# A change to a kernel

A Trainium2 kernel in raw Bass. Each change is traced through the code before it is run; then its result is given, and at the end why.

## The inputs

From the reference program:

~~~python
kernel_name = 'mk_adj_resnorm_d1_adj_r2_4fe635'
_drawn_inputs = setup_inputs
def setup_inputs(seed: int=0):
    np.random.seed(seed)
    _w = jnp.asarray
    def _rec_inputs():
        import jax
        import jax.numpy as jnp
        _gk = jax.random.key(seed)
        x = 7.22e-05 + 1 * jax.random.normal(jax.random.fold_in(_gk, 1), (32, 256, 256), jnp.float32)
        _a = jax.random.bernoulli(jax.random.fold_in(_gk, 2), 0.0625, (32, 256, 256))
        _a = jnp.logical_or(_a, jnp.swapaxes(_a, -1, -2))
        _a = jnp.logical_or(_a, jnp.eye(256, dtype=bool))
        _af = _a.astype(jnp.float32)
        _af = _af * jax.random.uniform(jax.random.fold_in(_gk, 3), (32, 256, 256), jnp.float32, 0.05, 1)
        adj = _af
        return (x, adj)
    x, adj = _rec_inputs()
    def _L0_gnn_setup():
        import jax, jax.numpy as jnp
        import numpy as np
        EMBED_DIM = 256
        NUM_HEADS = 8
        HEAD_DIM = EMBED_DIM // NUM_HEADS
        SCALE = HEAD_DIM ** (-0.5)
        B, S = (16, 512)
        key = jax.random.key(seed)
        ks = jax.random.split(key, 12)
        init = lambda k, shape: jax.random.normal(k, shape, dtype=jnp.float32) * EMBED_DIM ** (-0.5)
        return {'x': jax.random.normal(ks[0], (B, S, EMBED_DIM), dtype=jnp.float32), 'adj_matrix': jax.random.uniform(ks[1], (B, S, S), dtype=jnp.float32), 'bond_matrix': jax.random.uniform(ks[2], (B, S, S), dtype=jnp.float32), 'Wq': init(ks[3], (EMBED_DIM, EMBED_DIM)), 'bq': jnp.zeros((EMBED_DIM,), jnp.float32), 'Wk': init(ks[4], (EMBED_DIM, EMBED_DIM)), 'bk': jnp.zeros((EMBED_DIM,), jnp.float32), 'Wv': init(ks[5], (EMBED_DIM, EMBED_DIM)), 'bv': jnp.zeros((EMBED_DIM,), jnp.float32), 'Wo': init(ks[6], (EMBED_DIM, EMBED_DIM)), 'bo': jnp.zeros((EMBED_DIM,), jnp.float32), 'seq_len': S}
    _L0_gnn_all = _L0_gnn_setup()
    _L0_gnn_in = {k: v for k, v in _L0_gnn_all.items() if k in ('Wq', 'bq', 'Wk', 'bk', 'Wv', 'bv', 'Wo', 'bo')}
    del _L0_gnn_all
    return {'x': x, 'adj': adj, 'L0_gnn_Wq': _L0_gnn_in['Wq'], 'L0_gnn_bq': _L0_gnn_in['bq'], 'L0_gnn_Wk': _L0_gnn_in['Wk'], 'L0_gnn_bk': _L0_gnn_in['bk'], 'L0_gnn_Wv': _L0_gnn_in['Wv'], 'L0_gnn_bv': _L0_gnn_in['bv'], 'L0_gnn_Wo': _L0_gnn_in['Wo'], 'L0_gnn_bo': _L0_gnn_in['bo']}
def setup_inputs(seed=0):
    import zlib
    import numpy as np
    out = dict(_drawn_inputs(seed))
    spreads = {'L0_gnn_bq': (0.0, 0.457),
     'L0_gnn_bk': (0.0, 0.57),
     'L0_gnn_bv': (0.0, 0.1),
     'L0_gnn_bo': (0.0, 0.1)}
    factors = {}
    for name, (base, spread) in spreads.items():
        noise = np.random.default_rng([zlib.crc32(name.encode()), seed]).standard_normal(out[name].shape)
        drawn = base * np.exp(spread * noise) if base else spread * noise
        out[name] = jnp.asarray(drawn.astype(out[name].dtype))
    for name, factor in factors.items():
        out[name] = (out[name] * factor).astype(out[name].dtype)
    return out
~~~

## The kernel

This version passes the check below. Lines that stand in the diff are not repeated here, as marked.

~~~python
from contextlib import ExitStack
import concourse.bass as bass
from concourse import mybir
from concourse.alu_op_type import AluOpType as ALU
ACT = mybir.ActivationFunctionType
F32 = mybir.dt.float32
F32R = mybir.dt.float32r
P = 128
B, S, E = 32, 256, 256
H, D = 8, 32
T = S // P
J = P // D
PAIRS = B // 2
LOW = 64
ROWS = LOW + H
EPS = 1e-5
LOWEST = -3.4028234e38
# ... lines 18 to 29 stand in the diff
        def sb(name, shape, dt=F32):
            return ctx.enter_context(nc.sbuf_tensor(name, shape, dt))
        def bank(name):
            return ctx.enter_context(nc.psum_tensor(name, [P, 512], F32))
        def sem(name):
            return ctx.enter_context(nc.semaphore(name))
        xt = sb("xt", [P, T, 2 * S])
        xt_parts = sb("xt_parts", [P, 2, 2, T, 2 * S], F32R)
        xr = sb("xr", [P, 2, 2, T, E])
        adj_rows = sb("adj_rows", [P, 2, 2, T, S])
        adj_cols = sb("adj_cols", [P, 2, 2, T, S])
        w_parts = sb("w_parts", [P, 2, 4, T, E], F32R)
        b_q, b_k, b_v = (sb(f"b_{n}", [P, T]) for n in "qkv")
        b_o = sb("b_o", [1, E])
        bias = sb("bias", [P, E])
        whole = sb("whole", [P, 2, 512])
        parts = sb("parts", [P, 4, T * 512], F32R)
        stack = sb("stack", [P, 2, 2, J, T * 512], F32R)
# ... lines 48 to 60 stand in the diff
        scale = sb("scale", [P, 4, T])
        result = sb("result", [P, 2, T, E])
        ident = sb("ident", [P, P])
        ones = sb("ones", [P, P])
        w_whole = probs[:, 4:8, :].rearrange("p w (t e) -> p w t e", t=T)
        draft = probs[0:ROWS, 0:2, :].rearrange("p a (b k) -> p (a b) k", k=P)
        row_bank = [bank(f"row_bank{n}") for n in range(2)]
        col_bank = [bank(f"col_bank{n}") for n in range(COLUMN_BANKS)]
        ctx_bank = bank("ctx_bank")
        proj_bank = bank("proj_bank")
        out_bank = bank("out_bank")
        weights_in = sem("weights_in")
        x_in, adj_in, adj_t_in, stored = (
            [sem(f"{name}{n}") for n in range(2)] for name in ("x_in", "adj_in", "adj_t_in", "stored"))
        xt_in, xt_high, xt_low = sem("xt_in"), sem("xt_high"), sem("xt_low")
        w_high, w_cut = sem("w_high"), sem("w_cut")
        stacked = [[[sem(f"stacked{n}_{w}_{j}") for j in range(J)] for w in "kq"] for n in range(2)]
        cleared, drafted, constants = sem("cleared"), sem("drafted"), sem("constants")
        picked = sem("picked")
        bias_made, bias_ready = sem("bias_made"), sem("bias_ready")
        kq_made, kq_high, kq_low = sem("kq_made"), sem("kq_high"), sem("kq_low")
        v_made, v_ready = sem("v_made"), sem("v_ready")
        rows_made, rows_used = sem("rows_made"), sem("rows_used")
        top_high, top_cut, top_turned, shift_ready = (
            sem("top_high"), sem("top_cut"), sem("top_turned"), sem("shift_ready"))
        cols_made, masked, shifted, probs_ready = (
            sem("cols_made"), sem("masked"), sem("shifted"), sem("probs_ready"))
        folded_ready = sem("folded_ready")
        ctx_made, logs_ready, inverted, ctx_ready = sem("ctx_made"), sem("logs_ready"), sem("inverted"), sem("ctx_ready")
        ctx_high, ctx_low = sem("ctx_high"), sem("ctx_low")
        out_made, y_ready, stats_ready, mean_ready = (
            sem("out_made"), sem("y_ready"), sem("stats_ready"), sem("mean_ready"))
        var_added, sd_inverted, scale_ready = sem("var_added"), sem("sd_inverted"), sem("scale_ready")
        passed_dve, passed_pool = sem("passed_dve"), sem("passed_pool")
        x_ready, result_ready = sem("x_ready"), sem("result_ready")
        def flat(tile):
            return tile.rearrange("p a b c -> p (a b c)")
        out_d = out.rearrange("b (t p) e -> b p t e", p=P)
        def wait(eng, what, value):
            if not isinstance(value, int) or value > 0:
                eng.wait_ge(what, value)
# ... lines 102 to 107 stand in the diff
        def run_steps(eng, step):
            for g in range(-4, FIRST):
                step(g, g)
            with eng.Fori(0, LOOPS) as u:
# ... lines 112 to 118 stand in the diff
            return {
                "rows": loop or 0 <= g + 1 < B,
# ... lines 121 to 129 stand in the diff
        def nth(pair, kp):
            return pair // 2 if isinstance(pair, int) else turn[-1] + kp // 2
        block = ctx.enter_context(nc.Block())
        @block.sync
        def _(sp):
            for n, dram in enumerate((wk, wq, wv, wo)):
                sp.dma_start(w_whole[:, n], dram).then_inc(weights_in, 16)
            for tile, dram in ((b_q, bq), (b_k, bk), (b_v, bv), (b_o, bo)):
                sp.dma_start(tile[:], dram).then_inc(weights_in, 16)
            sp.dma_start(xt[:].rearrange("p t s -> p (t s)"), x_t[0]).then_inc(xt_in, 16)
            def step(g, k):
                if k % 2 == 0 or not todo(g, k)["kq"]:
                    return
                pair, kp = half(g, k, 3), (k + 3) // 2
                if not isinstance(g, int) or g + 5 < 2 * PAIRS:
                    wait(sp, xt_low, 2 * pair + 2)
                    sp.dma_start(xt[:].rearrange("p t s -> p (t s)"), x_t[pair + 1]).then_inc(xt_in, 16)
                for which in range(2):
                    wait(sp, kq_low, 4 * pair + 2 * which + 2)
                    for j in range(J):
                        wait(sp, cols_made, 8 * g + 2 * j + 2)
                        for group in range(J):
                            part = group % 2 if which == 0 else group // 2
                            sp.dma_start(stack[D * group:D * (group + 1), kp % 2, which, j, :].bitcast(F32),
                                         parts[D * j:D * (j + 1), 2 * which + part, :].bitcast(F32)
                                         ).then_inc(stacked[kp % 2][which][j], 16)
            run_steps(sp, step)
        @block.tensor
        def _(pe):
            def rows(n, kn, o):
                if o % T == 0:
                    for which in range(2):
                        pe.wait_ge(stacked[(kn // 2) % 2][which][o // T],
                                   nth(half(n, kn, -(kn % 2)), kn // 2) * (J * 16) + J * 16)
                wait(pe, rows_used, 8 * n + o - 1)
                q, key = head(kn // 2, 1, o, kn % 2), head(kn // 2, 0, o, kn % 2)
                for t in range(T):
                    last = nc.tensor.matmul(row_bank[o % 2][:, t * S:(t + 1) * S], q[:, t * P:(t + 1) * P], key,
# ... lines 168 to 249 stand in the diff
            for f in range(T):
                last = nc.tensor.matmul(out_bank[:, 0:E], b_v[:, f:f + 1].to_broadcast([P, P]), w_whole[:, 3, f, :],
                                        start=False, stop=(f == T - 1))
            last.then_inc(bias_made, 1)
            pe.wait_ge(bias_ready, 1)
            pe.wait_ge(picked, 1)
            pe.wait_ge(w_cut, 1)
            def step(g, k):
                do = todo(g, k)
                for o in range(H):
                    if do["rows"]:
# ... lines 261 to 283 stand in the diff
            def reduce_rows(n, kn, o):
                if o == 0:
                    dve.wait_ge(adj_in[(kn // 2) % 2], nth(half(n, kn, -(kn % 2)), kn // 2) * 16 + 16)
                dve.wait_ge(rows_made, 8 * n + o + 1)
                stand_apart(dve, passed_dve)
                for t in range(T):
                    tile = row_bank[o % 2][:, t * S:(t + 1) * S]
                    last = nc.vector.tensor_tensor_reduce(
                        tile, tile, adj_rows[:, (kn // 2) % 2, kn % 2, t, :], 1.0, LOWEST, ALU.mult, ALU.max,
                        top[:, kn % 2, t, o:o + 1])
                last.then_inc(rows_used, 1)
            def cut_tops(n, kn):
                dve.wait_ge(rows_used, 8 * n + 8)
                high, low = cut_top[:, kn % 2, :, 0:H], cut_top[:, kn % 2, :, LOW:ROWS]
                nc.vector.tensor_scalar(high, top[:, kn % 2], -1.0, None, ALU.mult).then_inc(top_high, 1)
                dve.wait_ge(top_high, n + 1)
                nc.vector.scalar_tensor_tensor(low, top[:, kn % 2], -1.0, high.bitcast(F32),
                                               ALU.mult, ALU.subtract).then_inc(top_cut, 1)
            def mask_cols(g, k, o):
# ... lines 303 to 309 stand in the diff
                dve.wait_ge(inverted, 2 * g + half_ + 1)
                wait(dve, ctx_low, 2 * g + half_ - 1)
                nc.vector.tensor_tensor(context[:, half_, :], ctx_bank[:, 0:S], inverse[:],
                                        ALU.mult).then_inc(ctx_ready, 1)
            def add_residual(g, k):
                dve.wait_ge(out_made, g + 1)
                dve.wait_ge(x_ready, g + 1)
                wait(dve, result_ready, g)
                nc.vector.tensor_tensor(y[:].rearrange("p t e -> p (t e)"), out_bank[:],
                                        xr[:, (k // 2) % 2, k % 2].rearrange("p t e -> p (t e)"),
                                        ALU.add).then_inc(y_ready, 1)
            def row_stats(g):
                dve.wait_ge(y_ready, g + 1)
                for t in range(T):
                    last = nc.vector.bn_stats(stats[:, t, :], y[:, t, :])
                last.then_inc(stats_ready, 1)
            def aggregate(g):
                dve.wait_ge(stats_ready, g + 1)
                wait(dve, scale_ready, g)
                stand_apart(dve, passed_dve)
                for t in range(T):
                    last = nc.vector.bn_aggr(mean_var[:, t, :], stats[:, t, :])
                last.then_inc(mean_ready, 1)
            nc.vector.memset(cut_top[:].bitcast(F32), 0.0)
            nc.vector.memset(scale[:, 1, :], -0.5)
            nc.vector.memset(ones[:], 1.0).then_inc(cleared, 1)
            dve.wait_ge(cleared, 1)
            dve.wait_ge(drafted, 3)
            nc.vector.tensor_copy(pick[:], draft).then_inc(picked, 1)
            dve.wait_ge(weights_in, 8 * 16)
            high = w_parts[:, 0].rearrange("p w t e -> p (w t e)")
            whole_w = probs[:, 4:8, :].rearrange("p w e -> p (w e)")
            nc.vector.tensor_copy(high, whole_w).then_inc(w_high, 1)
            dve.wait_ge(w_high, 1)
            nc.vector.tensor_tensor(w_parts[:, 1].rearrange("p w t e -> p (w t e)"), whole_w, high.bitcast(F32),
                                    ALU.subtract).then_inc(w_cut, 1)
            dve.wait_ge(bias_made, 1)
            nc.vector.tensor_copy(bias[:], out_bank[:, 0:E]).then_inc(bias_ready, 1)
            def step(g, k):
                do = todo(g, k)
                for o in range(H):
                    if do["rows"]:
                        reduce_rows(g + 1, k + 1, o)
                        if o == H - 1:
                            cut_tops(g + 1, k + 1)
                    if do["cols"]:
                        mask_cols(g, k, o)
                    if do["before"]:
                        if o == 1:
                            scale_context(g - 1, 0)
# ... lines 360 to 371 stand in the diff
            def load_masks(pair, kp):
                wait(act, masked, 16 * (pair - 1))
                act.dma_start(flat(adj_rows[:, kp % 2]), adj[pair]).then_inc(adj_in[kp % 2], 16)
                act.dma_start(flat(adj_cols[:, kp % 2]), adj_t[pair]).then_inc(adj_t_in[kp % 2], 16)
            def load_x(pair, kp):
                wait(act, y_ready, 2 * (pair - 1))
                act.dma_start(flat(xr[:, kp % 2]), x[pair]).then_inc(x_in[kp % 2], 16)
            def exp(g, k, o):
# ... lines 380 to 386 stand in the diff
                wait(act, ctx_ready, 2 * g + half_)
# ... lines 388 to 405 stand in the diff
                if c % 2 == 0:
                    last = pair - 1
                    for j in range(J):
                        wait(act, stacked[(kp - 1) % 2][c // 2][j], nth(last, kp - 1) * (J * 16) + J * 16
                             if not isinstance(pair, int) or pair > 0 else 0)
                b = (b_k if c < 2 else b_q)[:, c % 2:c % 2 + 1]
# ... lines 412 to 420 stand in the diff
                for t in range(T):
                    last = nc.scalar.activation(result[:, k % 2, t, :], y[:, t, :], ACT.Identity,
                                                bias=scale[:, 3, t:t + 1], scale=scale[:, 2, t:t + 1])
                last.then_inc(result_ready, 1)
            def store(g, k):
                act.wait_ge(result_ready, g + 1)
                act.dma_start(out_d[g], result[:, k % 2]).then_inc(stored[k % 2], 16)
            for n in range(2):
                act.sem_inc(stored[n], 16)
            nc.scalar.preload_act_table_set("natural_log_exp_and_others")
            act.wait_ge(weights_in, 8 * 16)
            act.wait_ge(picked, 1)
            act.wait_ge(w_cut, 1)
            def step(g, k):
# ... lines 435 to 465 stand in the diff
        @block.gpsimd
        def _(pool):
            def low_kq(pair, kp, c):
                pool.wait_ge(kq_high, 4 * pair + c + 1)
                cut = slice((c % 2) * 512, (c % 2 + 1) * 512)
                nc.gpsimd.tensor_tensor(parts[:, 2 * (c // 2) + 1, cut], whole[:, c % 2, :],
                                        parts[:, 2 * (c // 2), cut].bitcast(F32),
                                        ALU.subtract).then_inc(kq_low, 1)
            def low_x(pair, kp, t):
# ... lines 475 to 484 stand in the diff
                nc.gpsimd.tensor_tensor(folded[:, 2 * i:2 * i + 2, :], probs[:, 2 * i:2 * i + 2, 0:S],
                                        probs[:, 2 * i:2 * i + 2, S:2 * S], ALU.add).then_inc(folded_ready, 1)
            def add_bias(pair, kp, b):
                if b == 0:
                    pool.wait_ge(x_in[kp % 2], nth(pair, kp) * 16 + 16)
                tile = xr[:, kp % 2, b]
                nc.gpsimd.tensor_tensor(tile, tile, bias[:].unsqueeze(1).to_broadcast([P, T, E]),
                                        ALU.add).then_inc(x_ready, 1)
            def make_scale(g):
                pool.wait_ge(mean_ready, g + 1)
                wait(pool, result_ready, g)
                stand_apart(pool, passed_pool)
                nc.gpsimd.tensor_scalar(scale[:, 0, :], mean_var[:, :, 1], EPS, 1.0, ALU.add,
                                        ALU.mult).then_inc(var_added, 1)
                pool.wait_ge(var_added, g + 1)
                nc.gpsimd.tensor_tensor(scale[:, 2, :], scale[:, 0, :], scale[:, 1, :],
                                        ALU.pow).then_inc(sd_inverted, 1)
                pool.wait_ge(sd_inverted, 2 * g + 1)
                nc.gpsimd.tensor_tensor(scale[:, 3, :], mean_var[:, :, 0], scale[:, 2, :],
                                        ALU.mult).then_inc(sd_inverted, 1)
                pool.wait_ge(sd_inverted, 2 * g + 2)
                stand_apart(pool, passed_pool)
                nc.gpsimd.tensor_scalar(scale[:, 3, :], scale[:, 3, :], -1.0, 0.0, ALU.mult,
                                        ALU.add).then_inc(scale_ready, 1)
            nc.gpsimd.memset(ident[:], 0.0)
            nc.gpsimd.memset(draft, 0.0).then_inc(drafted, 1)
            pool.wait_ge(drafted, 1)
            nc.gpsimd.affine_select(out=ident[:], in_=ident[:], compare_op=ALU.not_equal, fill=1.0, base=0,
                                    pattern=[[-1, P]], channel_multiplier=1)
            nc.gpsimd.affine_select(out=draft, in_=draft, compare_op=ALU.not_equal, fill=1.0, base=0,
                                    pattern=[[-1, H], [0, P]], channel_multiplier=1).then_inc(drafted, 1)
            pool.wait_ge(drafted, 2)
            nc.gpsimd.affine_select(out=draft, in_=draft, compare_op=ALU.not_equal, fill=1.0, base=-LOW,
                                    pattern=[[-1, H], [0, P]], channel_multiplier=1).then_inc(drafted, 1)
            pool.wait_ge(cleared, 1)
            pool.wait_ge(drafted, 3)
            pool.memset(folded[:, 0, 0:1], 0.0).then_inc(constants, 1)
            pool.wait_ge(bias_ready, 1)
            def step(g, k):
                do = todo(g, k)
                for o in range(H):
                    if do["before"] and o == 0:
                        fold(g - 1, 3)
# ... lines 528 to 542 stand in the diff
    import concourse.bacc as bacc
    from concourse.bass_utils import run_bass_kernel_spmd
    def rows_in(w):
        return np.ascontiguousarray(w.transpose().reshape(T, P, -1).transpose(1, 0, 2))
    def by_tile(w):
        return w.reshape(J, T, D, -1).transpose(1, 0, 2, 3).reshape(w.shape)
    def pairs(a, order):
        a = a.reshape(PAIRS, 2, T, P, -1).transpose((0, 3, 1, 2, 4) if order == "b t" else (0, 3, 2, 1, 4))
        return np.ascontiguousarray(a.reshape(PAIRS, P, -1))
    x, adj = np.asarray(x), np.asarray(adj)
    wq, wk, wv, wo = (np.asarray(w) for w in (L0_gnn_Wq, L0_gnn_Wk, L0_gnn_Wv, L0_gnn_Wo))
    bq, bk, bv, bo = (np.asarray(b) for b in (L0_gnn_bq, L0_gnn_bk, L0_gnn_bv, L0_gnn_bo))
    data = {
        "x": pairs(x, "b t"),
        "x_t": pairs(x.transpose(0, 2, 1), "t b"),
        "adj": pairs(adj, "b t"),
        "adj_t": pairs(adj.transpose(0, 2, 1), "b t"),
        "wq": rows_in(by_tile(wq)),
        "wk": rows_in(by_tile(wk)),
        "wv": rows_in(wv),
        "wo": rows_in(wo),
        "bq": np.ascontiguousarray(by_tile(bq).reshape(T, P).transpose()),
        "bk": np.ascontiguousarray(by_tile(bk).reshape(T, P).transpose()),
        "bv": np.ascontiguousarray(bv.reshape(T, P).transpose()),
        "bo": bo.reshape(1, E),
    }
    nc = bacc.Bacc("TRN2", target_bir_lowering=False, num_devices=1)
    args = [nc.dram_tensor(f"in_{n}", a.shape, F32, kind="ExternalInput").ap() for n, a in data.items()]
    out = nc.dram_tensor("out", (B, S, E), F32, kind="ExternalOutput").ap()
    build(nc, *args, out)
    r = run_bass_kernel_spmd(nc, [{f"in_{n}": a for n, a in data.items()}], core_ids=[0])
    return r.results[0]["out"]
~~~

## The check

Each version is built for the chip and then run in the instruction-level simulator with its race detector on. The run must end, and the outputs must be finite and agree with the reference within bounds. A version can fail by a data race, a semaphore race, a deadlock, NaN or inf, wrong values, a read of memory that it has not written, or a refusal by the build. The simulator fills memory that was never written with NaN and refuses most reads of bytes that still belong to an earlier tile. The race detector takes semaphore waits and drains, with what follows from them, as order. Queue order serves between TensorE's matmuls and transposes, except in the row-tile case below; on another engine it does not order a compute instruction's write after an earlier compute instruction's read, whatever the distance. It also counts as data races, when nothing orders them, two engines on one PSUM bank and 32-partition quadrant, reads included; two matmuls from different row tiles of one tiling mode into one bank and quadrant; and two Pool instructions in which different Q7 cores both read or both write the same 16 partitions, the cores being counted from each operand's start partition. A wait on an engine's compute instruction covers its earlier compute instructions. Most reads of SBUF or PSUM bytes last written under another tensor's name are refused, padding included.

## Change 1, to the kernel above

~~~diff
--- before.py
+++ after.py
@@ -18,12 +18,13 @@
 BODY = 4
 FIRST = 3
 LOOPS = 6
-KQ_SLOTS = {(0, 6): 0, (1, 1): 1, (1, 4): 2, (1, 6): 3}
-V_SLOTS = {(0, 1): 0, (0, 4): 1}
-X_SLOTS = {(0, 2): 0, (0, 3): 1}
+KQ_SLOTS = {(0, 4): (0, 0), (0, 5): (0, 1), (0, 7): (1, 0), (1, 0): (1, 1),
+            (1, 2): (2, 0), (1, 3): (2, 1), (1, 5): (3, 0), (1, 6): (3, 1)}
+KQ_CUT_SLOTS = {(0, 6): 0, (1, 1): 1, (1, 4): 2, (1, 7): 3}
+OUT_SLOTS = {(0, 3): 0, (0, 4): 1, (1, 4): 0, (1, 5): 1}
+X_SLOTS = {(0, 0): 0, (0, 1): 1}
 TERMS = [(a, b, t) for a, b in ((0, 0), (0, 1), (1, 0)) for t in range(T)]
 COLUMN_BANKS = 3
-BANK_AGE = {0: 2, 1: 2, 2: 5}
 def build(nc, x, x_t, adj, adj_t, wq, wk, wv, wo, bq, bk, bv, bo, out):
     ctx = ExitStack()
     with ctx:
@@ -48,13 +49,13 @@
         v = sb("v", [P, 2, 2, T, E])
         top = sb("top", [P, 2, T, H])
         cut_top = sb("cut_top", [P, 2, T, ROWS], F32R)
-        shift = sb("shift", [ROWS, S], F32R)
+        shift = sb("shift", [ROWS, 2, S], F32R)
         pick = sb("pick", [ROWS, H, P], F32R)
         probs = sb("probs", [P, H, T * S])
         folded = sb("folded", [P, H, S])
         inverse = sb("inverse", [P, S])
         context = sb("context", [P, 2, S])
-        ctx_parts = sb("ctx_parts", [P, 2, 2, S], F32R)
+        ctx_parts = sb("ctx_parts", [P, 2, 2, 2, S], F32R)
         y = sb("y", [P, T, E])
         stats = sb("stats", [P, T, 6])
         mean_var = sb("mean_var", [P, T, 2])
@@ -102,6 +103,10 @@
         def head(pair, which, o, b):
             j, t = o // T, o % T
             return stack[:, pair % 2, which, j, t * 512 + b * S:t * 512 + (b + 1) * S]
+        def turned(k, o):
+            return (k - FIRST) % BODY * H + o
+        def col(k, o):
+            return col_bank[turned(k, o) % COLUMN_BANKS]
         def stand_apart(eng, passed):
             eng.sem_inc(passed, 1)
         turn = []
@@ -112,7 +117,7 @@
                 turn.append(u)
                 for k in range(FIRST, FIRST + BODY):
                     step(u * BODY + k, k)
-            for g in range(FIRST + LOOPS * BODY, B + 2):
+            for g in range(FIRST + LOOPS * BODY, B + 3):
                 step(g, g)
         def todo(g, k):
             loop = not isinstance(g, int)
@@ -121,9 +126,10 @@
                 "cols": loop or 0 <= g < B,
                 "before": loop or 0 <= g - 1 < B,
                 "second": loop or 0 <= g - 2 < B,
+                "third": loop or 0 <= g - 3 < B,
                 "kq": loop or 0 <= (g + 4) // 2 < PAIRS,
                 "x": k % 2 == 0 and (loop or (g + 4) // 2 < PAIRS),
-                "v": k % 2 == 0 and (loop or 0 <= (g + 2) // 2 < PAIRS),
+                "v": loop or 0 <= g + 2 < B,
             }
         def half(g, k, add):
             return (g + add) // 2 if isinstance(g, int) else turn[-1] * (BODY // 2) + (k + add) // 2
@@ -168,82 +174,87 @@
                                             start=(t == 0), stop=True, skip_group_check=True)
                 last.then_inc(rows_made, 1)
             def cols(g, k, o):
-                wait(pe, probs_ready, 8 * g + o - BANK_AGE.get(o, COLUMN_BANKS) + 1)
+                turn_slot = turned(k, o)
+                last_use = max(n for n in range(turn_slot - BODY * H, turn_slot)
+                               if n % (BODY * H) % COLUMN_BANKS == turn_slot % COLUMN_BANKS)
+                wait(pe, probs_ready, 8 * g + o - (turn_slot - last_use) + 1)
                 q, key = head(k // 2, 1, o, k % 2), head(k // 2, 0, o, k % 2)
                 for t in range(T):
-                    last = nc.tensor.matmul(col_bank[o % COLUMN_BANKS][:, t * S:(t + 1) * S],
+                    last = nc.tensor.matmul(col(k, o)[:, t * S:(t + 1) * S],
                                             key[:, t * P:(t + 1) * P], q,
                                             start=(t == 0), stop=True, skip_group_check=True)
                 last.then_inc(cols_made, 1)
-            def subtract_top(g, o):
+            def subtract_top(g, k, o):
                 if o == 0:
                     pe.wait_ge(shift_ready, g + 1)
                 pe.wait_ge(masked, 8 * g + o + 1)
-                nc.tensor.matmul(col_bank[o % COLUMN_BANKS][:], pick[:, o, :],
-                                 shift[:].unsqueeze(1).to_broadcast([ROWS, T, S]),
+                nc.tensor.matmul(col(k, o)[:], pick[:, o, :],
+                                 shift[:, k % 2].unsqueeze(1).to_broadcast([ROWS, T, S]),
                                  start=False, stop=True, skip_group_check=True).then_inc(shifted, 1)
             def turn_top(g, k):
                 pe.wait_ge(top_cut, g + 1)
-                before = half(g, k, 2) * 4 + 4 if k % 2 == 0 else half(g, k, 3) * 4 + 1
-                pe.wait_ge(kq_high, min(before, 4 * PAIRS) if isinstance(before, int) else before)
-                for t in range(T):
-                    last = nc.tensor.transpose(proj_bank[0:ROWS, t * P:(t + 1) * P],
+                pe.wait_ge(v_ready, min(g + 2, B) if isinstance(g, int) else g + 2)
+                wait(pe, y_ready, g - 2)
+                for t in range(T):
+                    last = nc.tensor.transpose(out_bank[0:ROWS, t * P:(t + 1) * P],
                                                cut_top[:, k % 2, t, :].bitcast(F32), ident[:])
                 last.then_inc(top_turned, 1)
-            def project_kq(pair, kp, c):
-                if c == 0:
-                    pe.wait_ge(xt_low, 2 * pair + 2)
-                    wait(pe, v_ready, 2 * pair)
-                else:
-                    pe.wait_ge(kq_high, 4 * pair + c)
-                if c == 1:
-                    wait(pe, shift_ready, 2 * pair - 2)
+            def project_kq(pair, kp, c, half_):
+                if half_ == 0:
+                    if c == 0:
+                        pe.wait_ge(xt_low, 2 * pair + 2)
+                    wait(pe, kq_high, 4 * pair + c)
                 features = slice((c % 2) * P, (c % 2 + 1) * P)
-                for n, (a, b, t) in enumerate(TERMS):
+                terms = len(TERMS) // 2
+                for n, (a, b, t) in enumerate(TERMS[half_ * terms:(half_ + 1) * terms]):
                     last = nc.tensor.matmul(proj_bank[:], w_parts[:, a, c // 2, t, features],
-                                            xt_parts[:, kp % 2, b, t, :],
-                                            start=(n == 0), stop=(n == len(TERMS) - 1))
-                last.then_inc(kq_made, 1)
-            def project_v(pair, kp, b):
-                if b == 0:
-                    pe.wait_ge(kq_high, 4 * pair + 4)
-                    wait(pe, shift_ready, 2 * pair - 1)
-                else:
-                    pe.wait_ge(v_ready, 2 * pair + 1)
-                for n in range(T):
-                    nodes = slice(b * S + n * P, b * S + (n + 1) * P)
+                                            xt_parts[:, kp % 2, b, t, :], start=(half_ == 0 and n == 0),
+                                            stop=(half_ == 1 and n == terms - 1), skip_group_check=True)
+                if half_ == 1:
+                    last.then_inc(kq_made, 1)
+            def project_v(n, kn):
+                wait(pe, shift_ready, n - 1)
+                wait(pe, y_ready, n - 4)
+                wait(pe, v_ready, n)
+                for tile in range(T):
+                    nodes = slice((kn % 2) * S + tile * P, (kn % 2) * S + (tile + 1) * P)
                     for i, (a, c, t) in enumerate(TERMS):
-                        last = nc.tensor.matmul(proj_bank[:, n * E:(n + 1) * E], xt_parts[:, kp % 2, a, t, nodes],
-                                                w_parts[:, c, 2, t, :], start=(n == 0 and i == 0),
+                        last = nc.tensor.matmul(out_bank[:, tile * E:(tile + 1) * E],
+                                                xt_parts[:, (kn // 2) % 2, a, t, nodes],
+                                                w_parts[:, c, 2, t, :], start=(tile == 0 and i == 0),
                                                 stop=(i == len(TERMS) - 1), skip_group_check=True)
                 last.then_inc(v_made, 1)
             def weigh_v(g, k, half_):
                 if half_ == 0:
                     pe.wait_ge(v_ready, g + 1)
                 wait(pe, ctx_ready, 2 * g + half_)
-                pe.wait_ge(folded_ready, 4 * g + 2 * half_ + 2)
-                heads = range(J * half_, J * half_ + J)
-                for t in range(T):
-                    for o in heads:
+                pe.wait_ge(probs_ready, 8 * g + J * half_ + J)
+                for t in range(T):
+                    for o in range(J * half_, J * half_ + J):
                         c = D * (o % J)
                         nc.tensor.matmul(ctx_bank[c:c + D, 0:S], v[:, (k // 2) % 2, k % 2, t, o * D:(o + 1) * D],
                                          probs[:, o, t * S:(t + 1) * S], start=(t == 0), stop=(t == T - 1),
                                          tile_position=(0, c))
-                for o in heads:
+            def sum_probs(g, half_):
+                pe.wait_ge(folded_ready, 4 * g + 2 * half_ + 2)
+                for o in range(J * half_, J * half_ + J):
                     c = D * (o % J)
                     last = nc.tensor.matmul(ctx_bank[c:c + D, S:2 * S], ones[:, 0:D], folded[:, o, :],
                                             start=True, stop=True, tile_position=(0, c))
                 last.then_inc(ctx_made, 1)
-            def project_out(g):
-                pe.wait_ge(ctx_low, 2 * g + 2)
-                wait(pe, y_ready, g)
-                for n in range(T):
-                    nodes = slice(n * P, (n + 1) * P)
-                    for i, (a, b, f) in enumerate(TERMS):
-                        last = nc.tensor.matmul(out_bank[:, n * E:(n + 1) * E], ctx_parts[:, a, f, nodes],
-                                                w_parts[:, b, 3, f, :], start=(n == 0 and i == 0),
-                                                stop=(i == len(TERMS) - 1), skip_group_check=True)
-                last.then_inc(out_made, 1)
+            def project_out(g, k, n):
+                if n == 0:
+                    pe.wait_ge(ctx_low, 2 * g + 2)
+                    pe.wait_ge(v_ready, min(g + 5, B) if isinstance(g, int) else g + 5)
+                    pe.wait_ge(shift_ready, min(g + 3, B) if isinstance(g, int) else g + 3)
+                    wait(pe, y_ready, g)
+                nodes = slice(n * P, (n + 1) * P)
+                for i, (a, b, f) in enumerate(TERMS):
+                    last = nc.tensor.matmul(out_bank[:, n * E:(n + 1) * E], ctx_parts[:, k % 2, a, f, nodes],
+                                            w_parts[:, b, 3, f, :], start=(n == 0 and i == 0),
+                                            stop=(i == len(TERMS) - 1), skip_group_check=True)
+                if n == T - 1:
+                    last.then_inc(out_made, 1)
             pe.wait_ge(constants, 1)
             pe.wait_ge(weights_in, 8 * 16)
             nc.tensor.matmul(out_bank[:, 0:E], ones[0:1, :], b_o[:], start=True, stop=False)
@@ -261,23 +272,27 @@
                         rows(g + 1, k + 1, o)
                     if do["cols"]:
                         cols(g, k, o)
-                    if do["kq"] and (k % 2, o) in KQ_SLOTS:
-                        project_kq(half(g, k, 3 + (k + 1) % 2), (k + 4) // 2, KQ_SLOTS[k % 2, o])
-                    if do["v"] and (k % 2, o) in V_SLOTS:
-                        project_v(half(g, k, 2), (k + 2) // 2, V_SLOTS[k % 2, o])
-                    if o == 3 and do["before"]:
-                        weigh_v(g - 1, k - 1, 1)
-                    if o == 0 and do["second"]:
-                        project_out(g - 2)
-                    if o == 7 and do["cols"]:
-                        weigh_v(g, k, 0)
                     if o == 0:
-                        if do["before"]:
-                            subtract_top(g - 1, H - 1)
                         if do["cols"]:
                             turn_top(g, k)
+                        if do["before"]:
+                            subtract_top(g - 1, k - 1, H - 1)
                     elif do["cols"]:
-                        subtract_top(g, o - 1)
+                        subtract_top(g, k, o - 1)
+                    if o == 1 and do["v"]:
+                        project_v(g + 2, k + 2)
+                    if o == 2 and do["before"]:
+                        weigh_v(g - 1, k - 1, 1)
+                    if o == 3 and do["before"]:
+                        sum_probs(g - 1, 1)
+                    if (k % 2, o) in OUT_SLOTS and do["second"]:
+                        project_out(g - 2, k - 2, OUT_SLOTS[k % 2, o])
+                    if do["kq"] and (k % 2, o) in KQ_SLOTS:
+                        project_kq(half(g, k, 3 + (k + 1) % 2), (k + 4) // 2, *KQ_SLOTS[k % 2, o])
+                    if o == 6 and do["cols"]:
+                        weigh_v(g, k, 0)
+                    if o == 7 and do["cols"]:
+                        sum_probs(g, 0)
             run_steps(pe, step)
         @block.vector
         def _(dve):
@@ -303,7 +318,7 @@
                 if o == 0:
                     dve.wait_ge(adj_t_in[(k // 2) % 2], nth(half(g, k, -(k % 2)), k // 2) * 16 + 16)
                 dve.wait_ge(cols_made, 8 * g + o + 1)
-                tile = col_bank[o % COLUMN_BANKS][:]
+                tile = col(k, o)[:]
                 nc.vector.tensor_tensor(tile, tile, adj_cols[:, (k // 2) % 2, k % 2].rearrange("p t s -> p (t s)"),
                                         ALU.mult).then_inc(masked, 1)
             def scale_context(g, half_):
@@ -360,12 +375,12 @@
                         if o == 5:
                             scale_context(g - 1, 1)
                     if do["second"]:
-                        if o == 2:
+                        if o == 6:
                             add_residual(g - 2, k - 2)
-                        if o == 3:
+                        if o == 7:
                             row_stats(g - 2)
-                        if o == 4:
-                            aggregate(g - 2)
+                    if do["third"] and o == 0:
+                        aggregate(g - 3)
             run_steps(dve, step)
         @block.scalar
         def _(act):
@@ -380,7 +395,7 @@
                 act.wait_ge(shifted, 8 * g + o + 1)
                 if o % J == 0:
                     wait(act, ctx_made, 2 * g - 1 + o // J)
-                nc.scalar.activation(probs[:, o, :], col_bank[o % COLUMN_BANKS][:], ACT.Exp,
+                nc.scalar.activation(probs[:, o, :], col(k, o)[:], ACT.Exp,
                                      scale=2.0 * float(D) ** -0.5).then_inc(probs_ready, 1)
             def invert(g, half_):
                 act.wait_ge(ctx_made, 2 * g + half_ + 1)
@@ -388,18 +403,18 @@
                 nc.scalar.activation(inverse[:], ctx_bank[:, S:2 * S], ACT.Ln).then_inc(logs_ready, 1)
                 act.wait_ge(logs_ready, 2 * g + half_ + 1)
                 nc.scalar.activation(inverse[:], inverse[:], ACT.Exp, scale=-1.0).then_inc(inverted, 1)
-            def cut_context(g, half_):
+            def cut_context(g, k, half_):
                 act.wait_ge(ctx_ready, 2 * g + half_ + 1)
-                wait(act, out_made, g)
-                nc.scalar.copy(ctx_parts[:, 0, half_, :], context[:, half_, :]).then_inc(ctx_high, 1)
+                wait(act, out_made, g - 1)
+                nc.scalar.copy(ctx_parts[:, k % 2, 0, half_, :], context[:, half_, :]).then_inc(ctx_high, 1)
             def cut_x(pair, kp, t):
                 if t == 0:
                     act.wait_ge(xt_in, 16 * pair + 16)
                     wait(act, v_made, 2 * pair - 2)
                 nc.scalar.copy(xt_parts[:, kp % 2, 0, t, :], xt[:, t, :]).then_inc(xt_high, 1)
-            def copy_shift(g):
+            def copy_shift(g, k):
                 act.wait_ge(top_turned, g + 1)
-                nc.scalar.copy(shift[:], out_bank[0:ROWS, 0:S]).then_inc(shift_ready, 1)
+                nc.scalar.copy(shift[:, k % 2], out_bank[0:ROWS, 0:S]).then_inc(shift_ready, 1)
             def cut_kq(pair, kp, c):
                 act.wait_ge(kq_made, 4 * pair + c + 1)
                 wait(act, kq_low, 4 * pair + c - 1)
@@ -412,9 +427,9 @@
                 nc.scalar.activation(whole[:, c % 2, :], proj_bank[:], ACT.Identity, bias=b)
                 nc.scalar.activation(parts[:, 2 * (c // 2), (c % 2) * 512:(c % 2 + 1) * 512],
                                      proj_bank[:], ACT.Identity, bias=b).then_inc(kq_high, 1)
-            def copy_v(pair, kp, b):
-                act.wait_ge(v_made, 2 * pair + b + 1)
-                nc.scalar.copy(v[:, kp % 2, b].rearrange("p t e -> p (t e)"), proj_bank[:]).then_inc(v_ready, 1)
+            def copy_v(n, kn):
+                act.wait_ge(v_made, n + 1)
+                nc.scalar.copy(v[:, (kn // 2) % 2, kn % 2].rearrange("p t e -> p (t e)"), out_bank[:]).then_inc(v_ready, 1)
             def normalise(g, k):
                 act.wait_ge(scale_ready, g + 1)
                 act.wait_ge(stored[k % 2], half(g, k, -(k % 2)) * 16 + 16)
@@ -435,31 +450,31 @@
                 do = todo(g, k)
                 for o in range(H):
                     if o == 0:
+                        if do["cols"]:
+                            copy_shift(g, k)
                         if do["before"]:
                             exp(g - 1, k - 1, H - 1)
-                        if do["cols"]:
-                            copy_shift(g)
-                        if do["v"]:
+                        if do["v"] and k % 2 == 0:
                             load_masks(half(g, k, 2), (k + 2) // 2)
                     elif do["cols"]:
                         exp(g, k, o - 1)
-                    if o == 4 and k % 2 == 1 and do["rows"]:
-                        load_x(half(g, k, 1), (k + 1) // 2)
-                    if do["kq"] and (k % 2, o) in KQ_SLOTS:
-                        cut_kq(half(g, k, 3 + (k + 1) % 2), (k + 4) // 2, KQ_SLOTS[k % 2, o])
-                    if do["v"] and (k % 2, o) in V_SLOTS:
-                        copy_v(half(g, k, 2), (k + 2) // 2, V_SLOTS[k % 2, o])
+                    if o == 1 and k % 2 == 0 and do["cols"]:
+                        load_x(half(g, k, 0), k // 2)
+                    if do["kq"] and (k % 2, o) in KQ_CUT_SLOTS:
+                        cut_kq(half(g, k, 3 + (k + 1) % 2), (k + 4) // 2, KQ_CUT_SLOTS[k % 2, o])
+                    if do["v"] and o == 2:
+                        copy_v(g + 2, k + 2)
+                    if do["before"] and o in (0, 4):
+                        invert(g - 1, o // 4)
                     if do["x"] and (k % 2, o) in X_SLOTS:
                         cut_x(half(g, k, 4), (k + 4) // 2, X_SLOTS[k % 2, o])
-                    if do["before"] and o in (0, 4):
-                        invert(g - 1, o // 4)
                     if do["before"] and o in (2, 6):
-                        cut_context(g - 1, o // 4)
-                    if do["second"]:
-                        if o == 6:
-                            normalise(g - 2, k - 2)
-                        if o == 7:
-                            store(g - 2, k - 2)
+                        cut_context(g - 1, k - 1, o // 4)
+                    if do["third"]:
+                        if o == 3:
+                            normalise(g - 3, k - 3)
+                        if o == 4:
+                            store(g - 3, k - 3)
             run_steps(act, step)
             for n in range(2):
                 act.wait_ge(stored[n], 16 * (B // 2) + 16)
@@ -475,10 +490,10 @@
                 pool.wait_ge(xt_high, 2 * pair + t + 1)
                 nc.gpsimd.tensor_tensor(xt_parts[:, kp % 2, 1, t, :], xt[:, t, :], xt_parts[:, kp % 2, 0, t, :].bitcast(F32),
                                         ALU.subtract).then_inc(xt_low, 1)
-            def low_context(g, half_):
+            def low_context(g, k, half_):
                 pool.wait_ge(ctx_high, 2 * g + half_ + 1)
-                nc.gpsimd.tensor_tensor(ctx_parts[:, 1, half_, :], context[:, half_, :],
-                                        ctx_parts[:, 0, half_, :].bitcast(F32), ALU.subtract).then_inc(ctx_low, 1)
+                nc.gpsimd.tensor_tensor(ctx_parts[:, k % 2, 1, half_, :], context[:, half_, :],
+                                        ctx_parts[:, k % 2, 0, half_, :].bitcast(F32), ALU.subtract).then_inc(ctx_low, 1)
             def fold(g, i):
                 pool.wait_ge(probs_ready, 8 * g + 2 * i + 2)
                 wait(pool, ctx_made, 2 * g - 1 + i // 2)
@@ -528,15 +543,15 @@
                     if do["x"] and (k % 2, o) in X_SLOTS:
                         low_x(half(g, k, 4), (k + 4) // 2, X_SLOTS[k % 2, o])
                     if do["before"] and o in (2, 6):
-                        low_context(g - 1, o // 4)
+                        low_context(g - 1, k - 1, o // 4)
                     if do["cols"] and o in (3, 5, 7):
                         fold(g, (o - 3) // 2)
-                    if do["kq"] and (k % 2, o) in KQ_SLOTS:
-                        low_kq(half(g, k, 3 + (k + 1) % 2), (k + 4) // 2, KQ_SLOTS[k % 2, o])
-                    if do["second"] and o == 5:
-                        make_scale(g - 2)
-                    if do["cols"] and k % 2 == 0 and o in (4, 6):
-                        add_bias(half(g, k, 0), k // 2, (o - 4) // 2)
+                    if do["kq"] and (k % 2, o) in KQ_CUT_SLOTS:
+                        low_kq(half(g, k, 3 + (k + 1) % 2), (k + 4) // 2, KQ_CUT_SLOTS[k % 2, o])
+                    if do["third"] and o == 1:
+                        make_scale(g - 3)
+                    if do["cols"] and o == 5:
+                        add_bias(half(g, k, -(k % 2)), k // 2, k % 2)
             run_steps(pool, step)
 def kernel(x, adj, L0_gnn_Wq, L0_gnn_bq, L0_gnn_Wk, L0_gnn_bk, L0_gnn_Wv, L0_gnn_bv, L0_gnn_Wo, L0_gnn_bo):
     import numpy as np
~~~

### Trace

1. Hunks in order.
 - Constants: KQ_SLOTS now holds (chunk, half); new KQ_CUT_SLOTS, OUT_SLOTS; X_SLOTS moves to (0,0),(0,1); V_SLOTS and BANK_AGE go.
 - `shift` gains a 2-deep dimension; `ctx_parts` gains one.
 - `turned`/`col` rotate col_bank over 32 turns; the tail runs to B+3; `todo` gains "third", and "v" runs each step.
 - TensorE: `cols`, `subtract_top`, `turn_top` (proj_bank to out_bank), `project_kq` halves, `project_v` into out_bank, `weigh_v` split into `sum_probs`, `project_out` halves, new order.
 - VectorE: `col`, residual at o=6, stats at 7, aggregate one step later.
 - ScalarE: `copy_shift` first, `copy_v` from out_bank, load_x, normalise, store moved.
 - Pool: low_context, make_scale, add_bias moved.

2. Space. `shift` adds 256*4 = 1024 B per partition; `ctx_parts` adds 2*2*256*4/2... it goes from 2*2*256*4 = 4096 to 8192 B. Growth is 5 KiB. The total: xt 4096; xt_parts 2*2*2*512*4 = 16384; xr 8192; adj_rows 8192; adj_cols 8192; w_parts 2*4*2*256*4 = 16384; b_* 24; b_o 1024; bias 1024; whole 4096; parts 16384; stack 2*2*4*1024*4 = 65536; v 8192; top 128; cut_top 2*2*72*4 = 1152; shift 2048; pick 4096; probs 8*512*4 = 16384; folded 8192; inverse 1024; context 2048; ctx_parts 8192; y 2048; small about 100; result 4096; ident 512; ones 512. The sum:
 4096+16384 = 20480; +8192*3 = 45056; +16384 = 61440; +2072 = 63512; +4096 = 67608; +16384 = 83992; +65536 = 149528; +8192 = 157720; +1280 = 159000; +2048 = 161048; +4096 = 165144; +16384 = 181528; +8192 = 189720; +1024+2048 = 192792; +8192 = 200984; +2048 = 203032; +100 = 203132; +4096 = 207228; +1024 = 208252.
 Usable is about 208 KiB = 212992. It fits by about 4.7 KB. The small tiles are stats 48, mean_var 16, scale 32, so 96 B; padding of a few tiles to 32 B does not use 4 KB.

3. PSUM: 2+3+3 = 8 banks, unchanged.

4. col rotation. `turned(k,o) = (k-3)%4*8+o`, 0..31, bank = turned%3. Slots 30, 31 are banks 0, 1; the next body's slot 0 is bank 0, slot 1 bank 1, slot 2 bank 2. For slot 0, candidates n in -32..-1 with n%32%3==0: -2 (30), so age 2. Slot 1: -1 (31) bank 1, age 2. Slot 2: slot 29 is bank 2, n=-3, age 5. Other slots: age 3. The wait for probs_ready is 8g+o-age+1, which covers the exp of the previous user. For g=0, k=0: (0-3)%4=1, turned 8; negative values skip. Python k=-1 as g-1: only used with g-1>=0. In the tail g=k=27 gives (24)%4=0, matching.
 In the queue `cols(g,k,o)` precedes `subtract_top(o-1)`. At age 2, cols at o needs exp(o-2). Exp(o-2) needs subtract_top(o-2), issued at o-1, before. At slot 0: exp of (g-1, 6), whose subtraction was issued at (g-1, o=7). Closed. At slot 1, exp(g-1,7) is needed: subtract_top(g-1,7) is issued at o=0 after turn_top.

5. out_bank users per step g on TensorE, in order: turn_top(g) at o=0, project_v(g+2) at o=1, and project_out(g-2) at (even: o=3,4; odd: o=4,5). Readers: copy_shift(g), copy_v(g+2), add_residual(g-2).
 turn_top(g) waits `v_ready >= min(g+2,B)`: project_v(n) raises v_ready to n+1; project_v(g+1) at step g-1 gives g+2. `y_ready >= g-2` covers add_residual(g-3), of step g-1. Good.
 project_v(g+2): n=g+2: shift_ready n-1 = g+1, copy_shift(g). y_ready n-4 = g-2: residual(g-3). v_ready n. Good.
 project_out(g'=g-2): v_ready g'+5 = g+3, copy_v(g+2). shift_ready g'+3 = g+1. y_ready g' = g-2. Good. At the tail g'=30 (g=32): min(35,32)=32, min(33,32)=32. Good. In the loop, g to 26: g'=24, no clamp needed. For turn_top in the loop, g up to 26, g+2=28. Good.
 First trips: project_v(0) at g=-2; bias_ready is awaited before step, covering the bias copy. Before g=-2, none.
 Does a project_out of half n=0 (start) then other matmuls to other banks matter? Between halves no other out_bank write: even 3, 4; odd 4, 5. Closed. The start clears the bank's bits; n=1 with start False overwrites. Transposes into 72 rows: fp32 transposes, ended before project_v's start=True matmul over 128 partitions. Closed.

6. proj_bank: KQ order across steps. Chunk 0 halves at (even,4),(even,5); chunk 1 at (even,7),(odd,0); chunk 2 (odd,2),(odd,3); chunk 3 (odd,5),(odd,6). Pair = half(g,k,3+(k+1)%2): k even adds 4, odd adds 3, so g=-4 gives pair 0, g=-3 gives (-3+3)//2=0. kp=(k+4)//2: k=-3 gives 0. Good. `kq` flag (g+4)//2 in 0..15; g=-4,-3. Good. Half 0 waits kq_high >= 4*pair+c: previous cut. Half 1 also waits, already met. xt_low at c=0: cut_x at (even,0),(even,1). Only proj_bank is used now by kq; reader cut_kq. Accumulating over two halves with interleaved matmuls in other banks leaves proj_bank bits alone. TERMS halves of 3: 6 terms all covered. Closed.
 Did w_parts xt_parts[kp%2] overwrite need waits? cut_x waits v_made >= 2*pair-2 for slot kp%2, whose last user is pair-2: project_v of samples 2pair-4, 2pair-3, giving v_made 2pair-2. Good; kq of pair-2 was earlier on TensorE. low_x's write follows xt_high. xt itself: the SP load waits xt_low 2*pair+2; low_x done implies high read done. Good.

7. cut_kq timing versus SP: cut_kq(c) at c%2==0 waits stacked for pair-1. SP at odd k issues its pair's DMAs after kq_low, with `cols_made >= 8*g+2*j+2`. At g=-3 this is negative. For SP step g odd: pair (g+3)/2, needs cols_made 8g+8 for which=0, j=3, i.e. cols(g,7). which=1 needs kq_low 4pair+4, from cut slot (1,7). Then rows(g+1's...) : rows(n=g+1=2pair-2). The stack for pair is first used by rows of sample 2*pair = g+3, issued at step g+2. There is time: the last DMAs issue at step g's end and rows(g+3) at step g+2 o=0. Is there overwriting? Stack slot kp%2 was used by pair-2: samples g-1 and g (2pair-4 = g-1, 2pair-3 = g). cols(g,2j+1) is the last user of j: wait 8g+2j+2. Good, rows earlier. Does cut_kq(pair,c=0) at even step g', slot (0,6), wait for pair-1 which=0 stacked, whose SP wait includes cols_made for g'-1, o=7: done. Good. c=2 at (1,4), the same pair, waits which 1 of pair-1. Good.
 cut_kq waits kq_low 4pair+c-1: `whole[c%2]` and parts reuse. Fine.
 Change from slot (1,6) to (1,7) for c=3: TensorE half at (1,6), cut at ScalarE o=7. Next chunk 0 at (0,4) of the next step. Good.

8. Deadlock walk, steady step g (even k), queue orders. TensorE o=0: rows(g+1,0) waits rows_used 8(g+1)-1, reduce_rows(g,6)... fine. cols(g,0). turn_top(g) waits top_cut g+1 (VectorE end of step g-1), v_ready g+2, y_ready g-2: residual(g-3) on VectorE at step g-1 o=6, needs out_made g-2 from step g-1. Good. subtract_top(g-1,7) waits masked(g-1,7), VectorE step g-1 o=7. Good.
 ScalarE o=0: copy_shift(g) waits top_turned; exp(g-1,7) waits shifted; load_masks(pair (g+2)/2) waits masked 16*(pair-1) = 8g: masks of g-1 done. Good. exp with o%4==0 waits ctx_made. Then invert(g-1,0): ctx_made 2g-1 from sum_probs(g-1,0) at TensorE step g-1 o=7; needs folded_ready 4(g-1)+2. fold(g-1,1) is Pool at o=5; good. Odd k, TensorE o=0 also runs project_kq(1,1), which waits kq_high for c=0's cut at (even,6): earlier. Good.
 cut_x(0) ScalarE o=0 even: xt_in. fine; v_made 2pair-2 with pair=(g+4)/2: g+2, project_v(g+1) of step g-1. Good.
 o=1: ScalarE exp(g,0) waits shifted(g,0), TensorE o=1, before project_v. exp(g,0) waits ctx_made 2g-1. This guards probs[0..3] from weigh_v(g-1,0). probs 4..7: exp(g,4) waits ctx_made 2g = sum_probs(g-1,1), TensorE o=3, before. exp(g,4) is at ScalarE o=5. sum_probs(g-1,1) waits folded 4g: fold(g-1,3) Pool o=0. Good.
 load_x at o=1 even waits y_ready 2(pair-1) with pair=g/2: g-2. add_residual(g-3) at step g-1: ready. Buffer xr[kp%2] last held pair-2: samples g-4, g-3. Good, y_ready g-2 covers g-3. add_bias at Pool o=5: x_in of pair; b=0 waits, b=1 next step relies on it. Tile b=k%2, pair half(g,k,-(k%2)), k//2. x_ready increments once per sample; add_residual(g) waits x_ready g+1. Pool b=1's wait is on an earlier Pool wait. Good. Previously the flag `rows` at odd; now `cols` even g 0..30. nth(pair,kp) for k=4, 6: kp 2, 3; in loop turn+kp//2=u+1; pairs 4u+4 over 2=2u+2, //2 = u+1. Good.

9. weigh_v(g,k,0) at o=6 waits probs_ready 8g+4: exp(g,3) at ScalarE o=4; needs shifted(g,3) at TensorE o=4. ScalarE o=4 even then holds nothing else blocked on later TensorE? invert(g-1,1) waits ctx_made 2g. Good. `ctx_ready >= 2g+0`: scale_context(g-1,1), VectorE o=5, which waits inverted and ctx_low 2(g-1)+0. Does VectorE o=5 come after reduce_rows(g+1,5), mask_cols(g,5)? TensorE issues those at o=5. Good. weigh_v(g-1,1) at o=2: ctx_ready 2g-1 = scale_context(g-1,0), VectorE o=1; inverted 2g-1 by ScalarE o=0 invert; but ScalarE o=0 invert follows exp(g-1,7). Good. ctx_ready covers the ScalarE read too, since inverted precedes. weigh_v now splits from sum_probs; the region `0:S` starts with start=True at t=0 clears the bank bits for the quadrant; sum start=True clears again, after accumulation ended. Between weigh_v at o=6 and sum at o=7, no other ctx_bank write. At o=2/o=3 likewise. Column tiles c with all 128 rows: row tile alike.
 weigh_v half 1: waits probs_ready 8(g-1)+8, exp(g-1,7): ScalarE o=0. weigh_v waits only v_ready at half 0. v slot overwrite: copy_v(g+2) at ScalarE o=2 writes v[((k+2)//2)%2, k%2], last held g-2. Reader weigh_v(g-2,1) at step g-1 o=2; does copy_v wait? v_made g+3 comes from project_v(g+2), on TensorE after weigh_v(g-2,1). Closed.

10. Does exp's probs overwrite need fold's read done? exp(g,0) waits ctx_made 2g-1, sum_probs needs folded. Yes. First project of w_whole in probs: bias matmuls read probs[:,4:8] before; exp(0,4) comes after bias through ctx_made? For g=0 half 1, ctx_made 0 is skipped; but masked/shifted follow TensorE. Closed.

11. shift[:,k%2]: copy_shift(g) overwrites sample g-2's; its reader subtract_top(g-2,7) was at step g-1 o=0, before turn_top(g), awaited by top_turned. Good. Written before read: subtract_top(g,0) waits shift_ready g+1. Moving copy_shift before exp(g-1,7): TensorE has turn_top first, matched.
 cut_top[k%2] overwritten by cut_tops(g+1) at step g end, last read turn_top(g-1). VectorE waits rows_used own; ordering to turn_top(g-1): rows_made(g+1..) issued after. Closed.
 top: unchanged.

12. ctx_parts: cut_context(g-1) slot waits out_made >= (g-1)-1 = g-2, so project_out(g-3) of the same parity, at step g-1. Good. low_context writes after ctx_high. `context[half]` reuse: scale_context waits ctx_low 2g+half-1. fine.
 project_out(g-2) waits ctx_low 2(g-2)+2: low_context(g-2,1) Pool step g-1 o=6. Good.

13. y and stats. add_residual(g-2) at o=6 writes y; waits result_ready g-2: normalise(g-3), ScalarE o=3 of step g. normalise waits scale_ready g-2, make_scale(g-3) Pool o=1, waits mean_ready g-2 from aggregate(g-3), VectorE o=0. Good. Does normalise at ScalarE o=3 block? Pool o=1 has X low_x etc. before; low_x(1) waits xt_high at ScalarE o=1. Good; Pool o=0 fold(g-1,3) waits exp(g-1,7).
 bn_stats overwrites stats at o=7 while aggregate(g-3) read them at o=0 on the same engine. Queue order does not order a write after a read. row_stats waits y_ready g-1 (its own increment from add_residual, which came after aggregate); "a wait on an engine's compute instruction covers its earlier compute instructions", so aggregate is covered. Also through result_ready. y overwritten: normalise read covered by result_ready, bn_stats by the same. mean_var overwrite waits scale_ready g. `scale[:,0]` make_scale waits result_ready. Good. Is aggregate's wait stats_ready met from the prior step: yes.

14. result[:,k%2] in normalise(g-3,k-3): stored[(k-3)%2] waits half(g-3,k-3,-((k-3)%2))*16+16; for loop k=3, k-3=0: half gives turn*2+0. g-3=4u, so 2u. Good. Python ints consistent.

15. Tail to B+3 = 35: g=32..34. Third at g=34: g-3=31, handled. SP step: kq false. Final store wait 16*16+16 stays. All "third" flags for g in 27..34 and the loop 3..26 (g-3 from 0) hold; at g=3..: `third` loop always true, u=0,k=3: sample 0. "second" at g=2 prologue gives project_out(0). "v" in loop g+2 to 28. Good. v for g 27..29 done.

16. VectorE and ScalarE at the same bank: col rotations are guarded in step 4. mask_cols reads after cols_made. rows unaffected. SP for reductions of xt: `g + 5 < 2*PAIRS` unchanged. adj buffers: load_masks at step even g waits masked 8g; it writes pair (g+2)/2, slot previously pair g/2-1, samples g-2, g-1. adj_rows readers: reduce_rows for g-1, VectorE earlier than masked(g-1). Good.
 xt_parts read by project_v(g+2): high via ScalarE and low via xt_low; project_kq waited xt_low earlier on TensorE. Good. The first matmul of v at g=-2 follows. Closed.

17. Deadlock candidates again: TensorE project_v at o=1 waits shift_ready g+1: copy_shift precedes everything at ScalarE o=0. ScalarE o=7 of an odd step, cut_kq(c=3), waits kq_made from TensorE o=6 and kq_low from Pool. Pool low_kq(c=2) at o=4. Good. cut_kq(c=1) at (1,1) waits kq_low of c=0. TensorE odd o=2 c=2 waits kq_high c=1: ScalarE o=1. exp(g,0) precedes; its subtraction is at TensorE o=1. Good. project_out at even o=3 waits v_ready from ScalarE o=2: copy_v needs exp(g,1), shifted at TensorE o=2. Good. VectorE o=6 residual waits out_made, o=5 at the latest, and result_ready, ScalarE o=3. At o=6 TensorE weigh_v(g,0) does not need VectorE o=6 residual. x_ready g-1 earlier. Good.

18. No fault stands. The riskiest access is out_bank's three-way sharing, closed by `v_ready, g + 5`, `shift_ready, g + 3` and `y_ready, n - 4`. SBUF remains about 4.7 KB inside the limit. Forecast: the version passes.

Verdict before the run: it passes the check (chance of passing: 83 in 100).

### Result

The version passed the check.

## Why change 1 passed

A near version failed with a data race:

~~~text
RaceCondition: Single-core race (core 0)
WRITE(shift) without proper synchronization with prior op READ(shift) which is PE instruction #172, but this WRITE is only synchronized with PE instructions through #171.
Prior Instruction I-624 :  PE Matmult wait:S[masked]>=8 out=[dt.float32@col_bank0_set:[[512, 128], [1, 512]]] in=[dt.float32r@shift_set:[[256, 72], [0, 2], [1, 256]], dt.float32r@pick_set+896:[[1024, 72], [1, 128]]] start_tensor_calc=False stop_tensor_calc=True tile_size=(128, 128) tile_position=(0, 0)  update:S[shifted]++1
[cut]
~~~

From that version to this one:

~~~diff
--- before.py
+++ after.py
@@ -50,5 +50,5 @@
         top = sb("top", [P, 2, T, H])
         cut_top = sb("cut_top", [P, 2, T, ROWS], F32R)
-        shift = sb("shift", [ROWS, S], F32R)
+        shift = sb("shift", [ROWS, 2, S], F32R)
         pick = sb("pick", [ROWS, H, P], F32R)
         probs = sb("probs", [P, H, T * S])
@@ -190,5 +190,5 @@
                 pe.wait_ge(masked, 8 * g + o + 1)
                 nc.tensor.matmul(col(k, o)[:], pick[:, o, :],
-                                 shift[:].unsqueeze(1).to_broadcast([ROWS, T, S]),
+                                 shift[:, k % 2].unsqueeze(1).to_broadcast([ROWS, T, S]),
                                  start=False, stop=True, skip_group_check=True).then_inc(shifted, 1)
             def turn_top(g, k):
@@ -413,7 +413,7 @@
                     wait(act, v_made, 2 * pair - 2)
                 nc.scalar.copy(xt_parts[:, kp % 2, 0, t, :], xt[:, t, :]).then_inc(xt_high, 1)
-            def copy_shift(g):
+            def copy_shift(g, k):
                 act.wait_ge(top_turned, g + 1)
-                nc.scalar.copy(shift[:], out_bank[0:ROWS, 0:S]).then_inc(shift_ready, 1)
+                nc.scalar.copy(shift[:, k % 2], out_bank[0:ROWS, 0:S]).then_inc(shift_ready, 1)
             def cut_kq(pair, kp, c):
                 act.wait_ge(kq_made, 4 * pair + c + 1)
@@ -452,5 +452,5 @@
                     if o == 0:
                         if do["cols"]:
-                            copy_shift(g)
+                            copy_shift(g, k)
                         if do["before"]:
                             exp(g - 1, k - 1, H - 1)
~~~

The move most likely to break is the one that puts `turn_top(g, k)` ahead of `subtract_top(g - 1, k - 1, H - 1)` on TensorE and `copy_shift` ahead of `exp(g - 1, k - 1, H - 1)` on ScalarE. `copy_shift(g)` waits only for `top_turned, g + 1`, which covers TensorE up to the transposes of sample g. The last subtraction of sample g-1 is queued after them and still reads `shift`.

With a single `shift[:]` this is the near version's failure. The message names a read at `pick_set+896`, which is head 7 (7 × 128), waiting for `masked` >= 8, so it is `subtract_top` of sample 0, PE instruction #172. The write is synchronized only through #171, which fits `turn_top(1)`; the only write to `shift` in the diff is in `copy_shift`, and the call that waits for `turn_top(1)` is `copy_shift(1)`.

The passing version gives the tile two slots. The write goes to `shift[:, k % 2]` and the matmul reads the same parity, so `copy_shift(g)` replaces sample g-2. That slot's last reader, `subtract_top` for sample g-2 and head 7, is queued in step g-1, before `turn_top(g)`, so `top_turned` covers it. The deciding rules are the stated check, under which a wait on an engine's compute instruction covers its earlier compute instructions, and the message, which shows that it does not cover later ones.

The trace in hindsight. The forecast was right. Step 11 decided it: it traces the slot's last reader, `subtract_top(g-2,7)`, to a place before `turn_top(g)`. It does not say that one slot would fail, and step 18 calls `out_bank` the riskiest access, whereas the near run broke on `shift`.

Step 6 is false in "Half 1 also waits, already met": `wait(pe, kq_high, 4 * pair + c)` stands under `if half_ == 0`, so half 1 has no wait and follows half 0 by TensorE queue order. Step 8 repeats the slip where it says that `project_kq(1,1)` at odd o=0, a half 1, waits for `kq_high`. The close is unaffected.

Step 17 misreads the `kq_low` waits. `wait(act, kq_low, 4 * pair + c - 1)` reaches back two chunks, so `cut_kq` with c=3 needs `low_kq` of c=1, not c=2, and with c=1 it needs c=3 of the pair before, not c=0. Those writes come earlier still, so no deadlock follows.

Two smaller slips change nothing. In step 5 it is `copy_v(n)`, not `project_v(n)`, that raises `v_ready`. In step 1 `low_context` is listed as moved, but it keeps its place at o=2 and o=6 and only gains the slot index.

The space total recounts to 208248 bytes against about 212,800; step 2 has 208252 because it takes about 100 bytes for the 96 of the small tiles. The pass settles for this checker the space margin and the `stats` overwrite that step 13 closed by the wait on `y_ready`; chip behaviour is not run.

To carry over. When a producer's step is moved ahead of the last consumer of the previous result in an engine's queue, check that the wait guarding the overwrite covers that consumer, or that the buffer has another slot whose last reader comes before the awaited instruction.
